# Filler matmuls on the TensorEngine during the recurrence slots of each round, to hold its clock up

A Trainium2 kernel in raw Bass, reviewed for correctness before it was run.

## The reference

~~~python
import numpy as np
import jax
import jax.numpy as jnp
def _softmax(x, axis=-1):
    return jax.nn.softmax(x, axis=axis)
def _gelu(x):
    return jax.nn.gelu(x, approximate=True)
def _silu(x):
    return jax.nn.silu(x)
def _sigmoid(x):
    return jax.nn.sigmoid(x)
def _layernorm(x, axis=-1, eps=1e-05):
    m = jnp.mean(x, axis=axis, keepdims=True)
    v = jnp.var(x, axis=axis, keepdims=True)
    return (x - m) / jnp.sqrt(v + eps)
def _scatter_add(tgt, idx, src, axis=0):
    return tgt.at[idx].add(src)
def _segment_sum(src, seg, n):
    return jax.ops.segment_sum(src, seg, n)
kernel_name = 'mk_prb_d1_jaxref_r8_db2e30'
def setup_inputs(seed: int=0):
    np.random.seed(seed)
    _w = jnp.asarray
    def _L0_attn_setup():
        import jax, jax.numpy as jnp
        import numpy as np
        B, T, D = (4, 256, 128)
        H, Kd = (4, 32)
        Vd = 64
        KEY_DIM, VAL_DIM = (H * Kd, H * Vd)
        CONV = 4
        EPS = 1e-06
        LN_EPS = 1e-05
        def _layernorm(x, g, b):
            m = jnp.mean(x, -1, keepdims=True)
            v = jnp.mean((x - m) ** 2, -1, keepdims=True)
            return (x - m) * jax.lax.rsqrt(v + LN_EPS) * g + b
        def _rmsnorm(x, w):
            return x * jax.lax.rsqrt(jnp.mean(x * x, -1, keepdims=True) + EPS) * w
        def _l2norm(x):
            return x * jax.lax.rsqrt(jnp.sum(x * x, -1, keepdims=True) + EPS)
        def _causal_conv_silu(x, w):
            t = x.shape[1]
            xp = jnp.pad(x, ((0, 0), (CONV - 1, 0), (0, 0)))
            y = xp[:, 0:t, :] * w[:, 0]
            for i in range(1, CONV):
                y = y + xp[:, i:i + t, :] * w[:, i]
            return jax.nn.silu(y)
        def _gated_delta_rule(q, k, v, g, beta):
            qT = jnp.moveaxis(q, 1, 0)
            kT = jnp.moveaxis(k, 1, 0)
            vT = jnp.moveaxis(v, 1, 0)
            gT = jnp.moveaxis(g, 1, 0)
            bT = jnp.moveaxis(beta, 1, 0)
            S0 = jnp.zeros((q.shape[0], H, Kd, Vd), q.dtype)
            def step(S, inp):
                q_t, k_t, v_t, g_t, b_t = inp
                S = S * jnp.exp(g_t)[..., None, None]
                kv = jnp.einsum('bhk,bhkv->bhv', k_t, S)
                delta = (v_t - kv) * b_t[..., None]
                S = S + k_t[..., :, None] * delta[..., None, :]
                o = jnp.einsum('bhk,bhkv->bhv', q_t, S)
                return (S, o)
            _, o = jax.lax.scan(step, S0, (qT, kT, vT, gT, bT))
            return jnp.moveaxis(o, 0, 1)
        def _forward(x, ln1_g, ln1_b, ln2_g, ln2_b, rms_in_w, Wq, Wk, Wv, conv_q_w, conv_k_w, conv_v_w, Wa, dt_bias, A_log, Wb, Wg, o_norm_w, Wo, W2, b2):
            b, t, _ = x.shape
            h = _layernorm(x, ln1_g, ln1_b)
            h = _rmsnorm(h, rms_in_w)
            q = _causal_conv_silu(h @ Wq, conv_q_w).reshape(b, t, H, Kd)
            k = _causal_conv_silu(h @ Wk, conv_k_w).reshape(b, t, H, Kd)
            v = _causal_conv_silu(h @ Wv, conv_v_w).reshape(b, t, H, Vd)
            q = _l2norm(q) * Kd ** (-0.5)
            k = _l2norm(k)
            g = -jnp.exp(A_log) * jax.nn.softplus(h @ Wa + dt_bias)
            beta = jax.nn.sigmoid(h @ Wb)
            o = _gated_delta_rule(q, k, v, g, beta)
            gate = (h @ Wg).reshape(b, t, H, Vd)
            o = _rmsnorm(o, o_norm_w) * jax.nn.silu(gate)
            enc = o.reshape(b, t, VAL_DIM) @ Wo
            x = x + enc
            h2 = _layernorm(x, ln2_g, ln2_b)
            x_out = jax.nn.gelu(h2 @ W2 + b2, approximate=False) + x
            return x_out
        key = jax.random.key(seed)
        ks = jax.random.split(key, 16)
        r = lambda k, shp, s=0.02: jax.random.normal(k, shp, dtype=jnp.float32) * s
        return {'x': jax.random.normal(ks[0], (B, T, D), dtype=jnp.float32), 'ln1_g': jnp.ones((D,), jnp.float32), 'ln1_b': jnp.zeros((D,), jnp.float32), 'ln2_g': jnp.ones((D,), jnp.float32), 'ln2_b': jnp.zeros((D,), jnp.float32), 'rms_in_w': jnp.ones((D,), jnp.float32), 'Wq': r(ks[1], (D, KEY_DIM)), 'Wk': r(ks[2], (D, KEY_DIM)), 'Wv': r(ks[3], (D, VAL_DIM)), 'conv_q_w': r(ks[4], (KEY_DIM, CONV), 0.3), 'conv_k_w': r(ks[5], (KEY_DIM, CONV), 0.3), 'conv_v_w': r(ks[6], (VAL_DIM, CONV), 0.3), 'Wa': r(ks[7], (D, H)), 'dt_bias': r(ks[8], (H,), 0.5), 'A_log': jnp.log(jax.random.uniform(ks[9], (H,), minval=1.0, maxval=16.0)), 'Wb': r(ks[10], (D, H)), 'Wg': r(ks[11], (D, VAL_DIM)), 'o_norm_w': jnp.ones((Vd,), jnp.float32), 'Wo': r(ks[12], (VAL_DIM, D)), 'W2': r(ks[13], (D, D)), 'b2': jnp.zeros((D,), jnp.float32)}
    _L0_attn_in = _L0_attn_setup()
    def _L0_ffn_setup():
        import jax, jax.numpy as jnp
        import numpy as np
        H_DIM, E_DIM = (128, 64)
        N_SHARED, N_ROUTED, TOP_K = (2, 16, 4)
        B, S = (4, 256)
        key = jax.random.key(seed)
        ks = jax.random.split(key, 6)
        sc = 1.0 / np.sqrt(H_DIM)
        ec = 1.0 / np.sqrt(E_DIM)
        return {'x': jax.random.normal(ks[0], (B, S, H_DIM), dtype=jnp.float32), 'shared_up': jax.random.uniform(ks[1], (N_SHARED, E_DIM, H_DIM), jnp.float32, -sc, sc), 'shared_down': jax.random.uniform(ks[2], (N_SHARED, H_DIM, E_DIM), jnp.float32, -ec, ec), 'routed_up': jax.random.uniform(ks[3], (N_ROUTED, E_DIM, H_DIM), jnp.float32, -sc, sc), 'routed_down': jax.random.uniform(ks[4], (N_ROUTED, H_DIM, E_DIM), jnp.float32, -ec, ec), 'router_w': jax.random.uniform(ks[5], (N_ROUTED, H_DIM), jnp.float32, -sc, sc)}
    _L0_ffn_in = _L0_ffn_setup()
    _d = {'L0_attn_x': _L0_attn_in['x'], 'L0_attn_ln1_g': _L0_attn_in['ln1_g'], 'L0_attn_ln1_b': _L0_attn_in['ln1_b'], 'L0_attn_ln2_g': _L0_attn_in['ln2_g'], 'L0_attn_ln2_b': _L0_attn_in['ln2_b'], 'L0_attn_rms_in_w': _L0_attn_in['rms_in_w'], 'L0_attn_Wq': _L0_attn_in['Wq'], 'L0_attn_Wk': _L0_attn_in['Wk'], 'L0_attn_Wv': _L0_attn_in['Wv'], 'L0_attn_conv_q_w': _L0_attn_in['conv_q_w'], 'L0_attn_conv_k_w': _L0_attn_in['conv_k_w'], 'L0_attn_conv_v_w': _L0_attn_in['conv_v_w'], 'L0_attn_Wa': _L0_attn_in['Wa'], 'L0_attn_dt_bias': _L0_attn_in['dt_bias'], 'L0_attn_A_log': _L0_attn_in['A_log'], 'L0_attn_Wb': _L0_attn_in['Wb'], 'L0_attn_Wg': _L0_attn_in['Wg'], 'L0_attn_o_norm_w': _L0_attn_in['o_norm_w'], 'L0_attn_Wo': _L0_attn_in['Wo'], 'L0_attn_W2': _L0_attn_in['W2'], 'L0_attn_b2': _L0_attn_in['b2'], 'L0_ffn_shared_up': _L0_ffn_in['shared_up'], 'L0_ffn_shared_down': _L0_ffn_in['shared_down'], 'L0_ffn_routed_up': _L0_ffn_in['routed_up'], 'L0_ffn_routed_down': _L0_ffn_in['routed_down'], 'L0_ffn_router_w': _L0_ffn_in['router_w']}
    _x0 = _d['L0_attn_x']
    _d['L0_attn_x'] = jax.random.normal(jax.random.fold_in(jax.random.key(seed), 1), (32, 256, 128), dtype=_x0.dtype)
    del _x0
    return _d
def reference(L0_attn_x, L0_attn_ln1_g, L0_attn_ln1_b, L0_attn_ln2_g, L0_attn_ln2_b, L0_attn_rms_in_w, L0_attn_Wq, L0_attn_Wk, L0_attn_Wv, L0_attn_conv_q_w, L0_attn_conv_k_w, L0_attn_conv_v_w, L0_attn_Wa, L0_attn_dt_bias, L0_attn_A_log, L0_attn_Wb, L0_attn_Wg, L0_attn_o_norm_w, L0_attn_Wo, L0_attn_W2, L0_attn_b2, L0_ffn_shared_up, L0_ffn_shared_down, L0_ffn_routed_up, L0_ffn_routed_down, L0_ffn_router_w):
    def _L0_attn_ref(x, ln1_g, ln1_b, ln2_g, ln2_b, rms_in_w, Wq, Wk, Wv, conv_q_w, conv_k_w, conv_v_w, Wa, dt_bias, A_log, Wb, Wg, o_norm_w, Wo, W2, b2):
        import jax, jax.numpy as jnp
        import numpy as np
        B, T, D = (4, 256, 128)
        H, Kd = (4, 32)
        Vd = 64
        KEY_DIM, VAL_DIM = (H * Kd, H * Vd)
        CONV = 4
        EPS = 1e-06
        LN_EPS = 1e-05
        def _layernorm(x, g, b):
            m = jnp.mean(x, -1, keepdims=True)
            v = jnp.mean((x - m) ** 2, -1, keepdims=True)
            return (x - m) * jax.lax.rsqrt(v + LN_EPS) * g + b
        def _rmsnorm(x, w):
            return x * jax.lax.rsqrt(jnp.mean(x * x, -1, keepdims=True) + EPS) * w
        def _l2norm(x):
            return x * jax.lax.rsqrt(jnp.sum(x * x, -1, keepdims=True) + EPS)
        def _causal_conv_silu(x, w):
            t = x.shape[1]
            xp = jnp.pad(x, ((0, 0), (CONV - 1, 0), (0, 0)))
            y = xp[:, 0:t, :] * w[:, 0]
            for i in range(1, CONV):
                y = y + xp[:, i:i + t, :] * w[:, i]
            return jax.nn.silu(y)
        def _gated_delta_rule(q, k, v, g, beta):
            qT = jnp.moveaxis(q, 1, 0)
            kT = jnp.moveaxis(k, 1, 0)
            vT = jnp.moveaxis(v, 1, 0)
            gT = jnp.moveaxis(g, 1, 0)
            bT = jnp.moveaxis(beta, 1, 0)
            S0 = jnp.zeros((q.shape[0], H, Kd, Vd), q.dtype)
            def step(S, inp):
                q_t, k_t, v_t, g_t, b_t = inp
                S = S * jnp.exp(g_t)[..., None, None]
                kv = jnp.einsum('bhk,bhkv->bhv', k_t, S)
                delta = (v_t - kv) * b_t[..., None]
                S = S + k_t[..., :, None] * delta[..., None, :]
                o = jnp.einsum('bhk,bhkv->bhv', q_t, S)
                return (S, o)
            _, o = jax.lax.scan(step, S0, (qT, kT, vT, gT, bT))
            return jnp.moveaxis(o, 0, 1)
        def _forward(x, ln1_g, ln1_b, ln2_g, ln2_b, rms_in_w, Wq, Wk, Wv, conv_q_w, conv_k_w, conv_v_w, Wa, dt_bias, A_log, Wb, Wg, o_norm_w, Wo, W2, b2):
            b, t, _ = x.shape
            h = _layernorm(x, ln1_g, ln1_b)
            h = _rmsnorm(h, rms_in_w)
            q = _causal_conv_silu(h @ Wq, conv_q_w).reshape(b, t, H, Kd)
            k = _causal_conv_silu(h @ Wk, conv_k_w).reshape(b, t, H, Kd)
            v = _causal_conv_silu(h @ Wv, conv_v_w).reshape(b, t, H, Vd)
            q = _l2norm(q) * Kd ** (-0.5)
            k = _l2norm(k)
            g = -jnp.exp(A_log) * jax.nn.softplus(h @ Wa + dt_bias)
            beta = jax.nn.sigmoid(h @ Wb)
            o = _gated_delta_rule(q, k, v, g, beta)
            gate = (h @ Wg).reshape(b, t, H, Vd)
            o = _rmsnorm(o, o_norm_w) * jax.nn.silu(gate)
            enc = o.reshape(b, t, VAL_DIM) @ Wo
            x = x + enc
            h2 = _layernorm(x, ln2_g, ln2_b)
            x_out = jax.nn.gelu(h2 @ W2 + b2, approximate=False) + x
            return x_out
        return _forward(x, ln1_g, ln1_b, ln2_g, ln2_b, rms_in_w, Wq, Wk, Wv, conv_q_w, conv_k_w, conv_v_w, Wa, dt_bias, A_log, Wb, Wg, o_norm_w, Wo, W2, b2)
    def _L0_ffn_ref(x, shared_up, shared_down, routed_up, routed_down, router_w):
        import jax, jax.numpy as jnp
        import numpy as np
        H_DIM, E_DIM = (128, 64)
        N_SHARED, N_ROUTED, TOP_K = (2, 16, 4)
        B, S = (4, 256)
        b, s, h = x.shape
        xt = x.reshape(-1, h)
        up_s = jnp.einsum('th,seh->tse', xt, shared_up)
        shared = jnp.einsum('tse,she->th', jax.nn.gelu(up_s, approximate=False), shared_down)
        probs = jax.nn.softmax(xt @ router_w.T, axis=-1)
        topk_p, topk_i = jax.lax.top_k(probs, TOP_K)
        gate = jnp.zeros_like(probs).at[jnp.arange(xt.shape[0])[:, None], topk_i].add(topk_p)
        up_r = jnp.einsum('th,reh->tre', xt, routed_up)
        act = jax.nn.gelu(up_r, approximate=False) * gate[:, :, None]
        routed = jnp.einsum('tre,rhe->th', act, routed_down)
        return (shared + routed).reshape(b, s, h)
    x = L0_attn_x
    xn = _layernorm(x, axis=-1)
    x = x + _L0_attn_ref(xn, L0_attn_ln1_g, L0_attn_ln1_b, L0_attn_ln2_g, L0_attn_ln2_b, L0_attn_rms_in_w, L0_attn_Wq, L0_attn_Wk, L0_attn_Wv, L0_attn_conv_q_w, L0_attn_conv_k_w, L0_attn_conv_v_w, L0_attn_Wa, L0_attn_dt_bias, L0_attn_A_log, L0_attn_Wb, L0_attn_Wg, L0_attn_o_norm_w, L0_attn_Wo, L0_attn_W2, L0_attn_b2) + _L0_ffn_ref(xn, L0_ffn_shared_up, L0_ffn_shared_down, L0_ffn_routed_up, L0_ffn_routed_down, L0_ffn_router_w)
    return x
_drawn_inputs = setup_inputs
def setup_inputs(seed=0):
    import zlib
    import numpy as np
    out = dict(_drawn_inputs(seed))
    spreads = {'L0_attn_ln1_g': (1.0, 0.6),
     'L0_attn_ln1_b': (0.0, 0.8),
     'L0_attn_ln2_g': (1.0, 0.6),
     'L0_attn_ln2_b': (0.0, 0.8),
     'L0_attn_rms_in_w': (1.0, 0.6),
     'L0_attn_o_norm_w': (1.0, 0.6),
     'L0_attn_b2': (0.0, 0.3)}
    factors = {'L0_attn_Wq': 4.512,
     'L0_attn_Wk': 4.483,
     'L0_attn_Wv': 4.498,
     'L0_attn_conv_q_w': 4.507,
     'L0_attn_conv_k_w': 4.418,
     'L0_attn_conv_v_w': 4.343,
     'L0_attn_Wa': 8.0,
     'L0_attn_dt_bias': 8.0,
     'L0_attn_A_log': 8.0,
     'L0_attn_Wb': 8.0,
     'L0_attn_Wg': 4.488,
     'L0_attn_Wo': 4.466,
     'L0_ffn_router_w': 2.788}
    for name, (base, spread) in spreads.items():
        noise = np.random.default_rng([zlib.crc32(name.encode()), seed]).standard_normal(out[name].shape)
        drawn = base * np.exp(spread * noise) if base else spread * noise
        out[name] = jnp.asarray(drawn.astype(out[name].dtype))
    for name, factor in factors.items():
        out[name] = (out[name] * factor).astype(out[name].dtype)
    return out
~~~

## The kernel before

This version passed the check below.

Parts that the change does not touch are left out, as marked.

~~~python
from contextlib import ExitStack
import concourse.bass as bass
from concourse import mybir
F32 = mybir.dt.float32
BF16 = mybir.dt.bfloat16
ALU = mybir.AluOpType
ACT = mybir.ActivationFunctionType
AX = mybir.AxisListType
P = 128
T = 256
SEQ = 4
N = SEQ * T
TILES = N // P
HALF = 512
C = 32
NC_SEQ = T // C
NCH = N // C
H = 4
KD = 32
VD = 64
TAPS = 4
PAD = TAPS - 1
E = 16
TOPK = 4
BLKS = 9
LN_EPS = 1e-5
EPS = 1e-6
G_LEAST = -200.0
C_IDENT, C_MEAN, C_HEAD, C_HEADQ, C_LATER, C_UPTO, C_BEFORE = 0, 128, 256, 384, 512, 640, 672
C_COLS = C_BEFORE + C
W_Q, W_K, W_V, W_G, W_AB = 0, 128, 256, 512, 768
W_COLS = W_AB + 2 * H
(V_LN1G, V_LN1B, V_LN2G, V_LN2B, V_RMS, V_ON0, V_ON1, V_B2, V_CONV) = (0, 1, 2, 3, 4, 5, 6, 7, 8)
V_COLS = V_CONV + 4 * TAPS
INV_IN_SLOTS = 4
TURN_AT, RESIDUAL_AT, NORM2_AT = (5, 7), 10, 14
STATS_AT, NORMALISE_AT = 20, 24
ENC_BEHIND, GATES_BEHIND, H2_BEHIND, W2_BEHIND = (0, 4), (0, 7), (1, 0), (1, 2)
def _jobs_a():
    jobs = [("xnT", 0), ("xnT", 1), ("xsT", 0), ("xsT", 1), ("rms", 0), ("rms", 1), ("router",), ("ab",)]
    jobs += [("qkv", b, hf) for b in range(2) for hf in range(2)]
    jobs += [(name, hf) for name in ("grow", "brow", "decay", "fromstart") for hf in range(2)]
    jobs += [("qkv", 2, hf) for hf in range(2)]
    jobs += [("l2", b, hf) for b in range(2) for hf in range(2)]
    jobs += [("qkv", 3, hf) for hf in range(2)]
    jobs += [("pairs", q) for q in range(4)] + [("gateT",)]
    for hf in range(2):
        jobs.append(("up", hf, 0))
        for m in range(BLKS):
            if m + 1 < BLKS:
                jobs += [("up", hf, m + 1), ("gate", hf, m + 1)]
            if (hf, m) == GATES_BEHIND:
                jobs += [("ogate", b, h2) for b in range(2) for h2 in range(2)]
    return jobs
JOBS_A = _jobs_a()
JOBS_B = [(name, hf) for name in ("enc", "h2T", "w2", "final") for hf in range(2)]
BANKS_A = (0, 1, 2)
BANK_Y, BANK_KS, BANK_D, BANK_O = 3, 4, 5, 6
BANKS_B = (7, BANK_KS)
def build(nc, x, consts, sel_in, wproj_in, wup_in, wdown_in, wo_in, w2_in, router_in, vecs_in, rowb_in,
          out, scr_a, scr_t):
    groups = x.shape[0] // N
    ctx = ExitStack()
    with ctx:
        def sb(name, shape, dt=F32):
            return ctx.enter_context(nc.sbuf_tensor(name, shape, dt))
        class Signal:
            def __init__(self, name, per, first=0):
                self.sem = ctx.enter_context(nc.semaphore(name))
                self.per, self.first = per, first
            def at(self, g, k):
                return g * self.per + (self.first + k)
        def chunks(ap):
            return ap.rearrange("p (c i) -> p c i", i=C)
        def tiles(ap):
            return ap.rearrange("p (t d) -> p t d", d=P)
        cst = sb("cst", [P, C_COLS])
        ident_b = sb("ident_b", [P, P], BF16)
        sel = sb("sel", [3 * E, (BLKS - 1) * P], BF16)
        wproj = sb("wproj", [P, W_COLS])
        wup = sb("wup", [P, BLKS, P])
        wdown = sb("wdown", [P, BLKS, P])
        wo = sb("wo", [P, 2, P])
        w2 = sb("w2", [P, P])
        wrout = sb("wrout", [P, E])
        vecs = sb("vecs", [P, V_COLS])
        rowb = sb("rowb", [P, 3 * H])
        neg_a = sb("neg_a", [P, H])
        exp_a = sb("exp_a", [P, H])
        spare = sb("spare", [P, 8])
        small = sb("small", [P, 8])
        K_LNEPS, K_EPS, K_EPSQ, K_ONE, K_MHALF = range(5)
        def k_(i):
            return small[:, i:i + 1]
        ident = cst[:, C_IDENT:C_IDENT + P]
        xin = sb("xin", [P, TILES, P])
        xn = sb("xn", [P, TILES, P])
        xs_ = sb("xs", [P, N])
        hT = sb("hT", [P, N])
        hn = sb("hn", [P, N])
        xnT = sb("xnT", [P, N])
        sq = sb("sq", [P, 2, N])
        rl = sb("rl", [P, 2, N])
        raw_ = sb("raw", [P, 4 * SEQ * (PAD + T)])
        conv = sb("conv", [P, 4, N])
        brow = sb("brow", [P, NCH, C])
        decay = sb("decay", [P, NCH, C])
        fromst = sb("fromst", [P, NCH, C])
        st = sb("st", [P, TILES, 6])
        mv = sb("mv", [P, TILES, 2])
        lnw = sb("lnw", [P, 4, TILES])
        rstd = sb("rstd", [P, TILES])
        rs2 = sb("rs2", [P, TILES])
        zab = sb("zab", [P, TILES, 2 * H])
        zabs = sb("zabs", [P, TILES, 2 * H])
        zexp = sb("zexp", [P, TILES, 2 * H])
        zln = sb("zln", [P, TILES, H])
        zden = sb("zden", [P, TILES, H])
        zrec = sb("zrec", [P, TILES, H])
        znum = sb("znum", [P, TILES, H])
        zsp = sb("zsp", [P, TILES, H])
        zbeta = sb("zbeta", [P, TILES, H])
        zg = sb("zg", [P, TILES, H])
        lmax = sb("lmax", [P, TILES])
        lsh = sb("lsh", [P, TILES, E])
        er = sb("er", [P, TILES, E])
        top8 = sb("top8", [P, TILES, 8])
        esum = sb("esum", [P, TILES])
        erec = sb("erec", [P, TILES])
        gt = sb("gt", [P, TILES, E])
        ngt = sb("ngt", [P, TILES])
        cum = sb("cum", [P, 3, TILES, 8 + E])
        cnt = sb("cnt", [P, TILES, E])
        keep = sb("keep", [P, TILES, E])
        keep2 = sb("keep2", [P, TILES, E])
        gun = sb("gun", [P, TILES, E])
        gfull = sb("gfull", [P, TILES, E])
        gres = sb("gres", [P, 2, TILES, E])
        gparts = sb("gparts", [P, TILES, 3, E], BF16)
        gpT = sb("gpT", [3 * E, N], BF16)
        gel = sb("gel", [P, 3, HALF])
        hid = sb("hid", [P, 3, HALF])
        xk = sb("xk", [P, TILES, P])
        xpn = sb("xpn", [P, TILES, P])
        ffnT = sb("ffnT", [P, N])
        ogate = sb("ogate", [P, 2, N])
        kg = sb("kg", [P, NCH, C])
        qg = sb("qg", [P, NCH, C])
        kend = sb("kend", [P, NCH, C])
        pt = sb("pt", [P, NCH, C])
        ttb = sb("ttb", [P, NCH, C])
        vtok = sb("vtok", [P, NCH, VD])
        egend = sb("egend", [P, NCH])
        state = sb("state", [P, SEQ, VD])
        sdec = sb("sdec", [P, SEQ, VD])
        resid = sb("resid", [P, SEQ, VD])
        delta = sb("delta", [P, SEQ, VD])
        o = sb("o", [P, NCH, VD])
        on = sb("on", [P, NCH, VD])
        og = sb("og", [P, 2, N])
        oms = sb("oms", [P, NCH])
        omr = sb("omr", [P, NCH])
        orr = sb("orr", [P, NCH])
        st2 = sb("st2", [P, TILES, 6])
        mv2 = sb("mv2", [P, TILES, 2])
        lnw2 = sb("lnw2", [P, TILES])
        rstd2 = sb("rstd2", [P, TILES])
        raw = raw_[:, :].rearrange("p (b s t) -> p b s t", s=SEQ, t=PAD + T)
        pmask, am, lane_m, lane_t = (raw_[:, n * N:(n + 1) * N] for n in range(4))
        pmask, am, lane_t = chunks(pmask), chunks(am), chunks(lane_t)
        xs, gcol, at = tiles(xs_[:, :]), chunks(xs_[:, :]), chunks(xs_[:, :])
        mcum = chunks(hT[:, :])
        ffn_a = hT
        gb = rl[:, :, :].rearrange("p k (t h r) -> p k t h r", h=H, r=C)
        lane_a, ttb0 = chunks(rl[:, 0, :]), chunks(rl[:, 1, :])
        kcol, bcol = chunks(sq[:, 0, :]), chunks(sq[:, 1, :])
        wproj_raw, sel_f = conv[:, 0, 0:W_COLS], conv[0:3 * E, 1, :]
        wo_raw = tiles(conv[:, 2, 0:2 * P])
        onf = on[:, :, :].rearrange("p c v -> p (c v)")
        of = o[:, :, :].rearrange("p c v -> p (c v)")
        x2, h2 = tiles(onf[:, 0:N]), tiles(onf[:, N:2 * N])
        h2T, gelT = of[:, 0:N], of[:, N:2 * N]
        ogf = og[:, :, :].rearrange("p a n -> p (a n)")
        xx2, sumT = tiles(ogf[:, 0:N]), ogf[:, N:2 * N]
        ps = ctx.enter_context(nc.psum_tensor("ps", [P, 8, 512], F32))
        loaded = Signal("weights_loaded", 0)
        cst_ready = Signal("constants_ready", 0)
        bank_at = {job: (BANKS_A[n % 3], n // 3) for n, job in enumerate(JOBS_A)}
        bank_at |= {job: (BANKS_B[n % 2], n // 2) for n, job in enumerate(JOBS_B)}
        uses = {b: sum(at_[0] == b for at_ in bank_at.values()) for b in (*BANKS_A, *BANKS_B)}
        full = {b: Signal(f"bank{b}_full", n) for b, n in uses.items()}
        free = {b: Signal(f"bank{b}_free", n, 1) for b, n in uses.items()}
        pool_a = Signal("pool_chain_a", 5)
        pool_n = Signal("pool_chain_norm", 5)
# ... lines 195 to 231 left out
        down_done = Signal("down_done", 2 * BLKS)
        y_evac = Signal("ffn_copied", 2, 1)
        s_ready = Signal("state_ready", 1 + NC_SEQ)
        ks_full = Signal("ks_full", NC_SEQ)
# ... lines 236 to 250 left out
        def bank(*job):
            return ps[:, bank_at[job][0], :]
        def room(g, *job):
            b, n = bank_at[job]
# ... lines 255 to 265 left out
        def half(ap2d, hf):
            return ap2d[:, hf * HALF:(hf + 1) * HALF]
        def bc_mid(ap, n):
            return ap.unsqueeze(1).broadcast_to([ap.shape[0], n, ap.shape[-1]])
        def bc_last(ap, n):
# ... lines 271 to 275 left out
        def by_seq(b):
            return ps[:, b, 0:SEQ * VD].rearrange("p (b v) -> p b v", v=VD)
        last_p = groups - 1
        block = ctx.enter_context(nc.Block())
# ... lines 280 to 326 left out
        def _(pool):
# ... lines 328 to 336 left out
            def masks(g, link):
                pool.wait_ge(conv_ready.sem, conv_ready.at(g, 2))
                pool.wait_ge(*copied(g, "decay", 1))
                pool.tensor_tensor(pmask, decay[:], bc_mid(cst[:, C_UPTO:C_UPTO + C], NCH), ALU.mult) \
                    .then_inc(mask_ready.sem, 1)
                pool.wait_ge(*copied(g, "brow", 1))
                link(pool.tensor_tensor(am, decay[:], brow[:], ALU.mult))
                pool.tensor_tensor(am, am, bc_mid(cst[:, C_BEFORE:C_BEFORE + C], NCH), ALU.mult) \
                    .then_inc(mask_ready.sem, 1)
            def split_gates(g, link):
# ... lines 347 to 367 left out
            def keep_ffn(p, g):
                if p is not None:
                    pool.wait_ge(sumT_ready.sem, sumT_ready.at(p, 1))
                pool.wait_ge(y_evac.sem, y_evac.at(g, 2))
                pool.tensor_tensor(ffnT[:], ffn_a[:], k_(K_ONE).broadcast_to([P, N]), ALU.mult) \
                    .then_inc(ffn_ready.sem, 1)
# ... lines 374 to 442 left out
        def _(act):
# ... lines 444 to 495 left out
            def slot(g, c, link):
# ... lines 497 to 520 left out
                if c == 6:
                    act.wait_ge(*full_of(g, "gateT"))
                    act.activation(gpT[:], ps[0:3 * E, bank_at[("gateT",)][0], :].bitcast(BF16), ACT.Copy) \
                        .then_inc(emptied("gateT"), 1)
                    gelu(g, 0, 0)
# ... lines 526 to 528 left out
            def norms(g):
                act.preload_act_table_set("natural_log_exp_and_others")
                for b2 in range(2):
                    for hf in range(2):
                        act.wait_ge(*full_of(g, "l2", b2, hf))
                        act.activation(half(rl[:, b2, :], hf), bank("l2", b2, hf), ACT.Ln,
                                       bias=k_(K_EPSQ if b2 == 0 else K_EPS)).then_inc(emptied("l2", b2, hf), 1)
                    act.wait_ge(*copied(g, "l2", b2, 0))
                    act.wait_ge(*copied(g, "l2", b2, 1))
# ... lines 538 to 543 left out
            def gelu(g, hf, m):
                n = hf * BLKS + m
                act.wait_ge(*full_of(g, "up", hf, m))
                if n >= 3:
                    act.wait_ge(down_done.sem, down_done.at(g, n - 2))
                dst = gel if m else hid
                act.activation(dst[:, n % 3, :], bank("up", hf, m), ACT.Gelu).then_inc(emptied("up", hf, m), 1)
            def y_copy(g, hf):
                act.wait_ge(down_done.sem, down_done.at(g, (hf + 1) * BLKS))
                act.activation(half(ffn_a, hf), ps[:, BANK_Y, :], ACT.Copy).then_inc(y_evac.sem, 1)
            def gates(g):
                for b2 in range(2):
# ... lines 556 to 579 left out
            def round_(p, g, after):
# ... lines 581 to 598 left out
                for hf in range(2):
                    for m in range(3 if hf == 0 else 0, BLKS):
                        gelu(g, hf, m)
                        if (hf, m - 1) == GATES_BEHIND:
# ... lines 603 to 618 left out
        def _(dve):
            for i, v in enumerate((LN_EPS, EPS, KD * EPS, 1.0, -0.5)):
                dve.memset(k_(i), v)
            dve.memset(cum[:], 0.0)
            for n, s in enumerate((*free.values(), y_stored, y_evac)):
                dve.memset(spare[:, n:n + 1], 0.0).then_inc(s.sem, 1)
            dve.memset(spare[:, 7:8], 0.0).then_inc(cst_ready.sem, 1)
# ... lines 626 to 628 left out
            dve.tensor_scalar(wo[:, 1, :], wo_raw[:, 1, :], vecs[:, V_ON1:V_ON1 + 1], None, ALU.mult)
            dve.tensor_copy(ident_b[:], ident)
            dve.tensor_copy(sel[:], sel_f).then_inc(cst_ready.sem, 1)
            dve.wait_ge(cst_ready.sem, 3)
# ... lines 633 to 667 left out
            def decay_and_beta(g, link):
# ... lines 669 to 674 left out
                dve.reciprocal(zrec[:], zden[:])
                link(dve.tensor_tensor(zg[:], zsp[:], bc_mid(neg_a[:, :], TILES), ALU.mult))
                link(dve.tensor_tensor(zbeta[:], znum[:], zrec[:], ALU.mult))
                dve.tensor_copy(gb[:, 1], bc_last(zbeta[:, :, :], C))
# ... lines 679 to 705 left out
            def slot(p, g, c, link):
# ... lines 707 to 716 left out
                if c == 1:
                    dve.wait_ge(*full_of(g, "ab"))
                    dve.tensor_tensor(zab[:], bank("ab")[:, 0:TILES * 2 * H].rearrange("p (t n) -> p t n", n=2 * H),
                                      bc_mid(rowb[:, 0:2 * H], TILES), ALU.add).then_inc(emptied("ab"), 1)
                if c == 2:
                    dve.wait_ge(*copied(g, "ab"))
# ... lines 723 to 729 left out
                    dve.wait_ge(*copied(g, "grow", 1))
                    dve.tensor_tensor(mcum, gcol, bc_mid(cst[:, C_UPTO:C_UPTO + C], NCH), ALU.mult) \
                        .then_inc(mcum_ready.sem, 1)
                if c == 3:
# ... lines 734 to 833 left out
            def inverse_step(j, link):
                m = lane_m[:, 0:(j + 1) * (C - 1 - j)].rearrange("p (l i) -> p l i", i=C - 1 - j)
                link(dve.tensor_tensor(m, bc_mid(lane_a[:, j, j + 1:C], j + 1),
                                       lane_t[:, 0:j + 1, j:j + 1].broadcast_to([P, j + 1, C - 1 - j]), ALU.mult))
                return dve.tensor_tensor(lane_t[:, 0:j + 1, j + 1:C], lane_t[:, 0:j + 1, j + 1:C], m,
                                         ALU.subtract)
            def round_(p, g, after):
# ... lines 841 to 862 left out
                if g is not None:
                    to_columns(g)
                    blocks = [(0, m) for m in range(3, BLKS)] + [(1, m) for m in range(1, BLKS)]
                    for j in range(INV_IN_SLOTS, C - 1):
                        ins = inverse_step(j, link_a)
                        if j < C - 2:
                            link_a(ins)
                        else:
                            ins.then_inc(inv_ready.sem, 1)
                        if j % 2 == 0:
                            product(g, *blocks[(j - INV_IN_SLOTS) // 2])
                        if j == INV_IN_SLOTS and p is not None:
                            out_mean(p, NC_SEQ - 1)
                        if j in TURN_AT and p is not None:
                            out_turn(p, NC_SEQ - 2 + TURN_AT.index(j), link_b)
                        if j == RESIDUAL_AT and p is not None:
                            residual(p, link_b)
                        if j == NORM2_AT and p is not None:
                            norm2(p)
                        if j == STATS_AT and after is not None:
                            statistics(after)
                        if j == NORMALISE_AT and after is not None:
                            normalise(after)
                    if p is not None:
                        output(p)
                    assert chain["a"] == dve_a.per, chain
                else:
                    out_mean(p, NC_SEQ - 1)
                    out_turn(p, NC_SEQ - 2, link_b)
                    out_turn(p, NC_SEQ - 1, link_b)
                    residual(p, link_b)
                    norm2(p)
                    output(p)
                if p is not None:
                    assert chain["b"] == dve_b.per, chain
            statistics(0)
            normalise(0)
            round_(None, 0, 1)
            with dve.Fori(0, groups - 2) as p:
                round_(p, p + 1, p + 2)
            round_(last_p - 1, last_p, None)
            round_(last_p, None, None)
        @block.tensor
        def _(pe):
            pe.wait_ge(loaded.sem, 160)
            pe.wait_ge(cst_ready.sem, 4)
            def one(g, job, lhs, rhs):
                pe.wait_ge(*room(g, *job))
                pe.matmul(bank(*job), lhs, rhs, start=True, stop=True).then_inc(filled(*job), 1)
            def turn(g, job, blocks):
                pe.wait_ge(*room(g, *job))
                for n, t in enumerate(blocks):
                    ins = pe.transpose(bank(*job)[:, n * P:(n + 1) * P], t, ident)
                ins.then_inc(filled(*job), 1)
            def hold():
                pe.ldweights(ident_b[:], tile_position=(0, 0))
            def heads(n, out_bank, width, lhs, rhs, start, stop):
                for h in range(H):
                    r = slice(h * C, (h + 1) * C)
                    ins = pe.matmul(ps[r, out_bank, n * width:(n + 1) * width], lhs(r), rhs(r),
                                    start=start, stop=stop, skip_group_check=True)
                return ins
            def project(g, b4):
                for hf in range(2):
                    one(g, ("qkv", b4, hf), wproj[:, b4 * P:(b4 + 1) * P], half(hn, hf))
            def features(g):
                for name, src, k in (("xnT", xn, 1), ("xsT", xs, 2)):
                    pe.wait_ge(xn_ready.sem, xn_ready.at(g, k))
                    for hf in range(2):
                        turn(g, (name, hf), [src[:, t, :] for t in range(4 * hf, 4 * hf + 4)])
            def slot(g, c):
                if c == 0:
                    for hf in range(2):
                        pe.wait_ge(hsq_ready.sem, hsq_ready.at(g, hf + 1))
                        one(g, ("rms", hf), cst[:, C_MEAN:C_MEAN + P], half(sq[:, 0, :], hf))
                    pe.wait_ge(*copied(g, "xnT", 0))
                    pe.wait_ge(*copied(g, "xnT", 1))
                    pe.wait_ge(*room(g, "router"))
                    for t in range(TILES):
                        ins = pe.matmul(bank("router")[:, t * E:(t + 1) * E], xnT[:, t * P:(t + 1) * P], wrout[:],
                                        start=True, stop=True)
                    ins.then_inc(filled("router"), 1)
                if c == 1:
                    pe.wait_ge(hn_ready.sem, hn_ready.at(g, 1))
                    pe.wait_ge(*room(g, "ab"))
                    for t in range(TILES):
                        ins = pe.matmul(bank("ab")[:, t * 2 * H:(t + 1) * 2 * H], hn[:, t * P:(t + 1) * P],
                                        wproj[:, W_AB:W_AB + 2 * H], start=True, stop=True)
                    ins.then_inc(filled("ab"), 1)
                    project(g, 0)
                if c == 2:
                    project(g, 1)
                    pe.wait_ge(gb_ready.sem, gb_ready.at(g, 1))
                    for name, k in (("grow", 0), ("brow", 1)):
                        for hf in range(2):
                            turn(g, (name, hf), [gb[:, k, t].rearrange("p h r -> p (h r)")
                                                 for t in range(4 * hf, 4 * hf + 4)])
                if c == 3:
                    pe.wait_ge(mcum_ready.sem, mcum_ready.at(g, 1))
                    mc = mcum.rearrange("p c i -> p (c i)")
                    for name, col in (("decay", C_LATER), ("fromstart", C_HEAD)):
                        for hf in range(2):
                            one(g, (name, hf), cst[:, col:col + P], half(mc, hf))
                    project(g, 2)
                if c == 4:
                    for b2 in range(2):
                        pe.wait_ge(sq_ready.sem, sq_ready.at(g, b2 + 1))
                        col = (C_HEADQ, C_HEAD)[b2]
                        for hf in range(2):
                            one(g, ("l2", b2, hf), cst[:, col:col + P], half(sq[:, b2, :], hf))
                    project(g, 3)
                if c == 5:
                    pairs(g)
                if c == 6:
                    turn_gates(g)
                    up(g, 0, 0)
                    pe.wait_ge(*copied(g, "gateT"))
                    up_and_gate(g, 0, 1)
                if c == 7:
                    down(g, 0, 0)
                    up_and_gate(g, 0, 2)
            def pairs(g):
                pe.wait_ge(kq_ready.sem, kq_ready.at(g, 2))
                for q in range(4):
                    pe.wait_ge(*room(g, "pairs", q))
                    hold()
                    for n in range(8):
                        cols = slice((8 * q + n) * C, (8 * q + n + 1) * C)
                        ins = heads(n, bank_at[("pairs", q)][0], 2 * C, lambda r: conv[r, 1, cols],
                                    lambda r: conv[r, 0:2, cols], True, True)
                    ins.then_inc(filled("pairs", q), 1)
            def turn_gates(g):
                pe.wait_ge(gparts_ready.sem, gparts_ready.at(g, 1))
                pe.wait_ge(*room(g, "gateT"))
                hold()
                gt_ps = bank("gateT").bitcast(BF16)
                for t in range(TILES):
                    ins = pe.transpose(gt_ps[0:3 * E, t * P:(t + 1) * P], gparts[:, t].rearrange("p s e -> p (s e)"),
                                       ident_b[:])
                ins.then_inc(filled("gateT"), 1)
            def up(g, hf, m):
                one(g, ("up", hf, m), wup[:, m, :], half(xnT, hf))
            def up_and_gate(g, hf, m):
                up(g, hf, m)
                one(g, ("gate", hf, m), sel[:, (m - 1) * P:m * P], half(gpT, hf))
            def down(g, hf, m):
                n = hf * BLKS + m
                if m == 0:
                    pe.wait_ge(*copied(g, "up", hf, 0))
                    pe.wait_ge(y_evac.sem, y_evac.at(g, hf))
                else:
                    pe.wait_ge(*copied(g, "gate", hf, m))
                pe.matmul(ps[:, BANK_Y, :], wdown[:, m, :], hid[:, n % 3, :], start=(m == 0),
                          stop=(m == BLKS - 1)).then_inc(down_done.sem, 1)
            def out_gates(p, g):
                if p is not None:
                    pe.wait_ge(og_ready.sem, og_ready.at(p, NC_SEQ))
                for b2 in range(2):
                    for hf in range(2):
                        one(g, ("ogate", b2, hf), wproj[:, W_G + b2 * P:W_G + (b2 + 1) * P], half(hn, hf))
            def chunk_first(p, c):
                if c == 0:
                    pe.wait_ge(free[BANK_KS].sem, free[BANK_KS].at(p, 0))
                    pe.wait_ge(scaled_ready.sem, scaled_ready.at(p, 3))
                    pe.wait_ge(ttb_ready.sem, ttb_ready.at(p, 1))
                    pe.wait_ge(pt_ready.sem, pt_ready.at(p, 1))
                pe.wait_ge(s_ready.sem, s_ready.at(p, c + 1))
                hold()
                for b in range(SEQ):
                    ins = heads(b, BANK_KS, VD, lambda r: kg[r, b * NC_SEQ + c, :],
                                lambda r: state[r, b, :], True, True)
                ins.then_inc(ks_full.sem, 1)
                if c:
                    pe.wait_ge(o_ready.sem, o_ready.at(p, c))
                    hold()
                for b in range(SEQ):
                    heads(b, BANK_O, VD, lambda r: qg[r, b * NC_SEQ + c, :], lambda r: state[r, b, :],
                          b == 0, False)
                pe.wait_ge(r_ready.sem, r_ready.at(p, c + 1))
                hold()
                for b in range(SEQ):
                    ins = heads(b, BANK_D, VD, lambda r: ttb[r, b * NC_SEQ + c, :],
                                lambda r: resid[r, b, :], True, True)
                ins.then_inc(d_full.sem, 1)
            def chunk_last(p, c):
                pe.wait_ge(d_ready.sem, d_ready.at(p, c + 1))
                hold()
                for b in range(SEQ):
                    ins = heads(b, BANK_D, VD, lambda r: kend[r, b * NC_SEQ + c, :],
                                lambda r: delta[r, b, :], True, True)
                ins.then_inc(ds_full.sem, 1)
                for b in range(SEQ):
                    ins = heads(b, BANK_O, VD, lambda r: pt[r, b * NC_SEQ + c, :],
                                lambda r: delta[r, b, :], False, True)
                ins.then_inc(o_full.sem, 1)
            def project_out(p):
                pe.wait_ge(og_ready.sem, og_ready.at(p, NC_SEQ))
                for hf in range(2):
                    pe.wait_ge(*room(p, "enc", hf))
                    for n in range(4):
                        t = 4 * hf + n
                        for v2 in range(2):
                            ins = pe.matmul(bank("enc", hf)[:, n * P:(n + 1) * P], og[:, v2, t * P:(t + 1) * P],
                                            wo[:, v2, :], start=(v2 == 0), stop=(v2 == 1))
                    ins.then_inc(filled("enc", hf), 1)
            def turn_h2(p):
                pe.wait_ge(h2_ready.sem, h2_ready.at(p, 1))
                for hf in range(2):
                    turn(p, ("h2T", hf), [h2[:, t, :] for t in range(4 * hf, 4 * hf + 4)])
            def project_w2(p):
                for hf in range(2):
                    pe.wait_ge(*copied(p, "h2T", hf))
                    one(p, ("w2", hf), w2[:], half(h2T, hf))
            def turn_out(p):
                pe.wait_ge(sumT_ready.sem, sumT_ready.at(p, 1))
                for hf in range(2):
                    turn(p, ("final", hf), [sumT[:, t * P:(t + 1) * P] for t in range(4 * hf, 4 * hf + 4)])
            def round_(p, g, after):
                for c in range(NC_SEQ):
                    if p is not None:
                        chunk_first(p, c)
                    if g is not None:
                        slot(g, c)
                    if p is not None:
                        chunk_last(p, c)
                if g is None:
                    project_out(p)
                    turn_h2(p)
                    project_w2(p)
                    turn_out(p)
                    return
                for hf in range(2):
                    if hf:
                        up(g, hf, 0)
                    for m in range(0 if hf else 1, BLKS):
                        if m + 1 < BLKS:
                            if (hf, m) != (0, 1):
                                up_and_gate(g, hf, m + 1)
                        down(g, hf, m)
                        if p is not None and (hf, m) == ENC_BEHIND:
                            project_out(p)
                        if (hf, m) == GATES_BEHIND:
                            out_gates(p, g)
                        if p is not None and (hf, m) == H2_BEHIND:
                            turn_h2(p)
                        if p is not None and (hf, m) == W2_BEHIND:
                            project_w2(p)
                if after is not None:
                    features(after)
                if p is not None:
                    turn_out(p)
            features(0)
            round_(None, 0, 1)
            with pe.Fori(0, groups - 2) as p:
                round_(p, p + 1, p + 2)
            round_(last_p - 1, last_p, None)
            round_(last_p, None, None)
def _constants():
    import numpy as np
    cst = np.zeros((P, C_COLS), np.float32)
    p = np.arange(P)
    head = (p[:, None] // C == p[None, :] // C).astype(np.float32)
    cst[:, C_IDENT:C_IDENT + P] = np.eye(P)
    cst[:, C_MEAN:C_MEAN + P] = 1.0 / P
    cst[:, C_HEAD:C_HEAD + P] = head
    cst[:, C_HEADQ:C_HEADQ + P] = head * KD
    cst[:, C_LATER:C_LATER + P] = head * (p[:, None] > p[None, :])
    cst[:, C_UPTO:C_UPTO + C] = p[:, None] % C <= np.arange(C)[None, :]
    cst[:, C_BEFORE:C_BEFORE + C] = p[:, None] % C < np.arange(C)[None, :]
    sel = np.zeros((3, E, BLKS - 1, 2, P // 2), np.float32)
    for e in range(E):
        sel[:, e, e // 2, e % 2, :] = 1.0
    return cst, sel.reshape(3 * E, (BLKS - 1) * P)
def kernel(L0_attn_x, L0_attn_ln1_g, L0_attn_ln1_b, L0_attn_ln2_g, L0_attn_ln2_b, L0_attn_rms_in_w, L0_attn_Wq,
           L0_attn_Wk, L0_attn_Wv, L0_attn_conv_q_w, L0_attn_conv_k_w, L0_attn_conv_v_w, L0_attn_Wa,
           L0_attn_dt_bias, L0_attn_A_log, L0_attn_Wb, L0_attn_Wg, L0_attn_o_norm_w, L0_attn_Wo, L0_attn_W2,
           L0_attn_b2, L0_ffn_shared_up, L0_ffn_shared_down, L0_ffn_routed_up, L0_ffn_routed_down,
           L0_ffn_router_w):
    import numpy as np
    import concourse.bacc as bacc
    from concourse.bass_utils import run_bass_kernel_spmd
    def a(v):
        return np.asarray(v)
    cst, sel = _constants()
    def halves(w):
        n = w.shape[0]
        return w.reshape(n, H, 2, VD // 2).transpose(0, 2, 1, 3).reshape(n, 2 * P)
    wproj = np.concatenate([a(L0_attn_Wq), a(L0_attn_Wk), halves(a(L0_attn_Wv)), halves(a(L0_attn_Wg)),
                            a(L0_attn_Wa), a(L0_attn_Wb)], axis=1)
    ups = np.concatenate([a(L0_ffn_shared_up), a(L0_ffn_routed_up)], axis=0).reshape(BLKS * P, P)
    downs = np.concatenate([a(L0_ffn_shared_down), a(L0_ffn_routed_down)], axis=0)
    conv_v = halves(a(L0_attn_conv_v_w).transpose()).transpose()
    onorm = np.tile(a(L0_attn_o_norm_w).reshape(2, 1, VD // 2), (1, H, 1)).reshape(2, P)
    vecs = np.stack([a(L0_attn_ln1_g), a(L0_attn_ln1_b), a(L0_attn_ln2_g), a(L0_attn_ln2_b),
                     a(L0_attn_rms_in_w), onorm[0], onorm[1], a(L0_attn_b2)], axis=1)
    vecs = np.concatenate([vecs, a(L0_attn_conv_q_w), a(L0_attn_conv_k_w), conv_v[0:P], conv_v[P:]], axis=1)
    rowb = np.concatenate([a(L0_attn_dt_bias), np.zeros(H, np.float32), a(L0_attn_A_log)])
    arrays = {
        "x": a(L0_attn_x).reshape(-1, P),
        "consts": cst,
        "sel": sel,
        "wproj": wproj,
        "wup": ups.transpose().reshape(P, BLKS, P),
        "wdown": downs.transpose(0, 2, 1).reshape(BLKS, P, P).transpose(1, 0, 2),
        "wo": halves(a(L0_attn_Wo).transpose()).reshape(P, 2, P).transpose(2, 1, 0),
        "w2": a(L0_attn_W2),
        "router": a(L0_ffn_router_w).transpose(),
        "vecs": vecs,
        "rowb": np.broadcast_to(rowb, (P, 3 * H)),
    }
    arrays = {f"in_{k}_dram": np.ascontiguousarray(v) for k, v in arrays.items()}
    nc = bacc.Bacc("TRN2", target_bir_lowering=False, num_devices=1)
    args = [nc.dram_tensor(k, v.shape, mybir.dt.from_np(v.dtype), kind="ExternalInput").ap()
            for k, v in arrays.items()]
    out = nc.dram_tensor("out_dram", (arrays["in_x_dram"].shape[0], P), F32, kind="ExternalOutput").ap()
    scr_a = nc.dram_tensor("scratch_a_dram", (H, C, NCH, C), F32, kind="Internal").ap()
    scr_t = nc.dram_tensor("scratch_t_dram", (H, NCH, C, C), F32, kind="Internal").ap()
    build(nc, *args, out, scr_a, scr_t)
    r = run_bass_kernel_spmd(nc, [arrays], core_ids=[0])
    return r.results[0]["out_dram"].reshape(L0_attn_x.shape)
~~~

## The change

During the serial chunk recurrence the TensorEngine often waits on other engines, and its activity-gated clock falls back. The change adds `keep_clock(n)`, which issues bf16 identity matmuls of 512 columns into the feed-forward accumulator bank while that bank is idle. Four run before `chunk_first` and two before `chunk_last` in slots 0 to 6. A wait at the head of the round makes sure the previous group's accumulator has been copied out, and from slot 7 on the bank goes back to the feed-forward product.

~~~diff
--- before.py
+++ after.py
@@ -35,8 +35,11 @@
 INV_IN_SLOTS = 4
 TURN_AT, RESIDUAL_AT, NORM2_AT = (5, 7), 10, 14
 STATS_AT, NORMALISE_AT = 20, 24
 ENC_BEHIND, GATES_BEHIND, H2_BEHIND, W2_BEHIND = (0, 4), (0, 7), (1, 0), (1, 2)
+FFN_SLOT = 7
+CLOCK_FIRST = (4, 4, 4, 4, 4, 4, 4)
+CLOCK_LAST = (2, 2, 2, 2, 2, 2, 2)
 def _jobs_a():
     jobs = [("xnT", 0), ("xnT", 1), ("xsT", 0), ("xsT", 1), ("rms", 0), ("rms", 1), ("router",), ("ab",)]
     jobs += [("qkv", b, hf) for b in range(2) for hf in range(2)]
     jobs += [(name, hf) for name in ("grow", "brow", "decay", "fromstart") for hf in range(2)]
@@ -1019,8 +1022,11 @@
                     pe.wait_ge(og_ready.sem, og_ready.at(p, NC_SEQ))
                 for b2 in range(2):
                     for hf in range(2):
                         one(g, ("ogate", b2, hf), wproj[:, W_G + b2 * P:W_G + (b2 + 1) * P], half(hn, hf))
+            def keep_clock(n):
+                for _ in range(n):
+                    pe.matmul(ps[:, BANK_Y, :], ident_b[:], bc_mid(ident_b[:, :], HALF // P), start=True, stop=True)
             def chunk_first(p, c):
                 if c == 0:
                     pe.wait_ge(free[BANK_KS].sem, free[BANK_KS].at(p, 0))
                     pe.wait_ge(scaled_ready.sem, scaled_ready.at(p, 3))
@@ -1077,14 +1083,18 @@
                 pe.wait_ge(sumT_ready.sem, sumT_ready.at(p, 1))
                 for hf in range(2):
                     turn(p, ("final", hf), [sumT[:, t * P:(t + 1) * P] for t in range(4 * hf, 4 * hf + 4)])
             def round_(p, g, after):
+                if p is not None:
+                    pe.wait_ge(y_evac.sem, y_evac.at(p, 2))
                 for c in range(NC_SEQ):
                     if p is not None:
+                        keep_clock(CLOCK_FIRST[c] if c < FFN_SLOT else 0)
                         chunk_first(p, c)
                     if g is not None:
                         slot(g, c)
                     if p is not None:
+                        keep_clock(CLOCK_LAST[c] if c < FFN_SLOT else 0)
                         chunk_last(p, c)
                 if g is None:
                     project_out(p)
                     turn_h2(p)
~~~

## The check

The check is the build for the chip, then a run in the instruction-level simulator with its race detector on. The run must end, and the outputs must be finite and agree with the reference within bounds. The ways it can end:

A. it passes
B. a data race: two accesses to the same memory (SBUF, PSUM or DRAM) that nothing orders, a PSUM bank conflict among them
C. a semaphore race: a wait that different increments can meet, or an increment or clear that is not ordered with a wait and can change what the wait sees
D. deadlock or hang: instructions wait on each other for ever, whether the build finds the cycle, the simulator stops, or the run times out
E. NaN or inf turns up in an output or on the way
F. wrong values: finite, but they differ from the reference by more than the check allows
G. a read of memory that was never written or still holds another tile's data, or an access out of bounds
H. the build refuses the kernel: no space, an operand or instruction that the hardware rules do not allow, or a check of the builder such as low-precision accumulation
I. the chip stops the program with an error

## The review, before the run

**PSUM bank 3 (`BANK_Y`).** This is the only memory the new code writes. The bank map gives 0, 1, 2 to `BANKS_A`, 7 and 4 to `BANKS_B`, and 4, 5, 6 to KS, D and O. So bank 3 has one old writer, `down`, and one reader, `y_copy` on ACT.

- The danger is a filler overwriting the second half of group p before ACT has read it.
- The new line is `pe.wait_ge(y_evac.sem, y_evac.at(p, 2))`. With `Signal("ffn_copied", 2, 1)`, `at(p, 2)` is 2p + 3.
- The DVE memset gives 1 and each group gives two ACT increments, so after group p the count is 1 + 2(p + 1) = 2p + 3. The wait therefore needs both copies of group p.
- The group is right: in `round_(p, g)` the product of p ran in the round before, and g = p + 1 has not started. `round_(None, 0, 1)` issues no filler.

**Filler against the next product.** `down(g, 0, 0)` is issued in `slot` at c == 7. Both calls use `if c < FFN_SLOT else 0` with `FFN_SLOT = 7`, so the last filler precedes `chunk_last(p, 6)`.

- No filler lands between `start=(m == 0)` and `stop=(m == BLKS - 1)`. Each filler opens and closes its own group.
- `down(g, 0, 0)` has start set, so filler values are overwritten. TensorE writes land in program order.
- The O group stays open across `keep_clock(CLOCK_LAST[c])`. It lies in bank 6, and the Trainium skill's PSUM page confines a starting matmul's clear to its own bank.

**Semaphore counts.** Fillers carry no `then_inc`, so `down_done`, `ks_full` and the bank signals keep their totals. The wait at 2p + 3 equals the one `down(p + 1, 0, 0)` already makes, because `at(p + 1, 0)` is 2(p + 1) + 1. In the rounds with a g it only moves earlier; in the last round, which has no `down(p + 1, 0, 0)`, it is new. The DVE increment precedes every ACT increment, since `down(0, 0, 0)` needs the count at 1.

**Deadlock.** This is the place that deserves the least trust, because the wait moves from slot 7 to the head of the round and part of ACT's `round_` is not shown.

- It would hang if ACT reached `y_copy(p, 1)` only after something PE produces in slots 0 to 6 of the next round.
- `y_copy` itself waits for `down_done.at(g, 18)`, which PE has issued by the end of the previous round. The `gelu` and `ogate` inputs also come from that round.
- Pool's `keep_ffn(p, g)` asks for `y_evac.at(g, 2)` with the same g. The last group's copy cannot sit in a g slot of `round_(last_p, None, None)`, which has no g. Both point to a copy at the end of round g.
- PE finishes `features(after)` and `turn_out(p)` before it meets the new wait, so neither is withheld from ACT or DVE.

**Operands and build rules.**

- `bc_mid(ident_b[:, :], HALF // P)` is [128, 4, 128], so 512 moving columns go into a 512-column fp32 bank. A multi-dimensional moving operand with a flat output is already used in `pairs` (`conv[r, 0:2, cols]`).
- The stride of 0 on a PE operand is new here, but it is only a read pattern. bf16 operands with fp32 output already occur in the `gate` job.
- The tuples have seven entries, and index 7 is never evaluated because of the conditional.

**Uninitialised data.** PE waits for `cst_ready` at 4 before anything else, and DVE writes `ident_b` ahead of the increments that complete that count. `hold()` already reads it. Filler results are 0 or 1, so no NaN arises.

**Weights and tile positions.** Fillers load full-array weights. Every `heads` sequence after a wait still begins with `hold()`, and each matmul names its own stationary operand, so no later matmul relies on weights left in the array.

**Loop trips.** There are 8 groups. The wait is affine in `p`, like `og_ready.at(p, NC_SEQ)`, and holds in the loop and in both peeled rounds.

Chances: A 92%, B 2%, C 1%, D 2%, E 0.5%, F 0.5%, G 0.5%, H 1%, I 0.5%.

Forecast: A

## The result

The version passed the check.

## Which parts matter

Each of these was run through the same check:

- the change without its part at lines 1081 to 1083 (from `for c in range(NC_SEQ):`) of the kernel before: failed with a data race ("PsumBankConflict: PSUM bank conflict (core 0): PE WRITE(ps) and the earlier Activation READ(ps) both use PSUM bank 3, partitions 0-31, and nothing orders them: the earlier instruction is Activation instruction #781 and engine PE is only synchronized with Activation instructions through #780. Two engines may not access one 2048-byte PSUM bank within the same 32-partition quadrant at the same time, reads included and whether or not their bytes overlap (here partitions 0-127 on Activation and 0-127 on PE): the bank is one single-ported RAM per partition and")

## Why

**Bank 3 between the copy-out and the filler.** `BANK_Y` is 3, and no job in `BANKS_A` or `BANKS_B` uses it. Its shown writer before the change is `down`. Its shown reader is `y_copy`, which reads `ps[:, BANK_Y, :]` on ACT and then increments `y_evac`. The filler in `keep_clock` is a second PE writer, and it does not wait for ACT itself.

The order comes from one new line at the head of `round_`: `pe.wait_ge(y_evac.sem, y_evac.at(p, 2))`. With `Signal("ffn_copied", 2, 1)` the target is 2p + 3. The DVE memset gives 1, and each group's two copies give 2, so the count reaches 2p + 3 only after both copies of group p. No higher count is possible at that point, because the copies of the next group need products that PE issues from slot 7 on. In the last round p is 7, and the target 17 is 1 + 16.

The run with a part left out decides that this wait is needed. By the line count, that part holds the added wait and the `CLOCK_FIRST` filler, so the `CLOCK_LAST` fillers remained, with no wait on `y_evac` for the second copy of group p before them; `down(p, 1, 0)` in the round before asks only for the first. The tool reported "PE WRITE(ps) and the earlier Activation READ(ps) both use PSUM bank 3", with PE "only synchronized with Activation instructions through #780" and the read being #781. The waits already present did not order the filler behind the read. Taking fillers away cannot add a conflict, so the missing wait explains the failure. The wait removed with both fillers kept was not run.

**The exact target.** `y_evac.at(p, 1)` would be 2p + 2 and would leave the second half's read unordered. `y_evac.at(g, 2)` would be 2p + 5 in a round with g = p + 1. Its increments depend on `down` of group g, which PE issues from slot 7 on, after the wait, so PE would block itself. Neither slip was run.

**Filler against the next product.** `slot(g, 7)` calls `down(g, 0, 0)`, which opens the accumulation with `start=(m == 0)`. Both calls use `if c < FFN_SLOT else 0`, so the last filler stands before `chunk_last(p, 6)`. Without the guard on the second call, a filler would come between `slot(g, 7)` and `chunk_last(p, 7)`. It would overwrite the first partial sum, provided the tuple had an eighth entry; with seven the build would stop on the index. Not run.

**The open group in bank 6.** `CLOCK_LAST` fillers run while `BANK_O` holds a group begun in `chunk_first` and closed in `chunk_last`. The filler's `start=True` clears only written-bits of its own bank, as the Trainium skill's PSUM page states, so the O sums keep accumulating.

**No new cycle.** In code order PE issues all eighteen `down` of a group in one round, then `features(after)` and `turn_out(p)`, and meets the new wait only at the head of the following round. `y_copy(g, 1)` waits for `down_done.at(g, 18)`, which PE has then already supplied. The same value was awaited before by `down(p + 1, 0, 0)` in every round but the last, since `at(p + 1, 0)` is also 2p + 3. The calls to `y_copy` are among the lines left out; the pass shows that no hang arises from their place.

**What is not settled.** No run tells which fillers matter, whether the counts 4 and 2 are good, or whether any time is gained.

## On a chip

The check says nothing of the purpose: whether six fillers a slot hold the TensorEngine's clock up, and whether that repays the time they take in front of `chunk_first` and `chunk_last`. The Trainium skill's TensorE page says that the clock follows activity in a free-running window of about 3.4 µs, so the gain has to be timed on a chip; no timing is shown.

## The review in hindsight

The review was right, and the step that decided it was the count on `y_evac`: "The wait therefore needs both copies of group p." It also named the right danger, "a filler overwriting the second half of group p before ACT has read it", and the run without that part failed with this kind of conflict on bank 3.

It put least trust in deadlock and closed it partly by inference from `keep_ffn` and the last round, since ACT's `round_` is not shown in full; the pass bears that out. It did not ask whether the waits already in `chunk_first` would have ordered the filler without the new line. The run answers that they would not. There is no real flaw in the reasoning.

## What to carry to other kernels

Filler work whose result nobody reads is still a writer: find the last reader of the PSUM bank it borrows and count the semaphore value that proves this reader has finished. Waits that serve other data need not cover it; here the run without the wait and the first filler call raced although `chunk_first` has many waits. Check the other end too: the last filler must stand before the matmul that opens the bank's next accumulation, because a starting matmul overwrites what it covers and clears the written-bits of that bank in the quadrants it writes. A filler over the same elements between that opening and the read of the finished sum would destroy it.
